# A change to a kernel

A Trainium2 kernel in raw Bass. Each change is traced through the code before it is run; then its result is given, and at the end why.

## The inputs

The reference program's inputs, by name, type and shape:

~~~text
x: float32 [4, 512, 512]
ctx_1024: float32 [4, 512, 256]
L0_attn_w_atten: float32 [1536, 512]
L0_attn_w_proj: float32 [512, 512]
L0_xattn_Wq: float32 [128, 256]
L0_xattn_bq: float32 [128]
L0_xattn_Wk: float32 [128, 256]
L0_xattn_bk: float32 [128]
L0_ffn_W_router: float32 [512, 8]
L0_ffn_We_gate: float32 [8, 512, 352]
L0_ffn_We_up: float32 [8, 512, 352]
L0_ffn_We_down: float32 [8, 352, 512]
L0_ffn_Ws_gate: float32 [512, 704]
L0_ffn_Ws_up: float32 [512, 704]
L0_ffn_Ws_down: float32 [704, 512]
~~~

## The kernel

This version passes the check below. Parts that the changes do not touch are left out, as marked.

~~~python
from contextlib import ExitStack
import numpy as np
import concourse.bass as bass
from concourse import mybir
P = 128
F32 = mybir.dt.float32
F32R = mybir.dt.float32r
I32 = mybir.dt.int32
ALU = mybir.AluOpType
ACT = mybir.ActivationFunctionType
AX_X = mybir.AxisListType.X
BATCHES, TOKENS, DIM = 4, 512, 512
CTX = 256
HEADS, HDIM = 16, 32
EXPERTS, EDIM = 8, 352
SHARED = 2
SLOTS = EXPERTS + SHARED
TT = TOKENS // P
TILES = BATCHES * TT
CC = DIM // P
GROUPS = HEADS * HDIM // P
GH = P // HDIM
STEPS = GROUPS * TT
ALL_STEPS = BATCHES * STEPS
ALL_GROUPS = BATCHES * GROUPS
LEAST = 2
ROUTED_TILES = 2 * TILES + 2 * (EXPERTS - 2)
SLOT_COLS = ROUTED_TILES + 2
# ... lines 29 to 37 left out
PLACES = STEPS * GH
FFN_PLACE = BATCHES * PLACES + 4
QUERIES, KEYS = (-1, -1, 1, 1), (3, 5, 7, 7)
# ... lines 41 to 66 stand in the diff
    project=((16, 16, 17, 17), (18, 18, 19, 19), (20, 20, 21, 21), (22, 22, 23, 23)), add_projected=(18, 20, 22, 24),
    second_stats=(19, 21, 23, 25), second_variance=(26,), attention_turn=(25, 26, 27, 27), attention_copy=(25, 26, 27, 28),
# ... lines 69 to 81 stand in the diff
        weight = sb("weight", [P, 2, TILES])
        slot_i = sb("slot_i", [P, 2, TILES], I32)
# ... lines 84 to 112 stand in the diff
        mx = sb("mx", [P, 2, GH])
        nb = sb("nb", [P, 2, GH])
        sums = sb("sums", [P, 2, GH])
        rsum = sb("rsum", [P, 2, GH])
# ... lines 117 to 123 stand in the diff
        bias_sb = sb("bias_sb", [P, 2])
        iota8 = sb("iota8", [P, TT, EXPERTS])
        power = sb("power", [P, TT])
        class Norm:
            def __init__(self, name):
# ... lines 129 to 132 left out
                self.stats_made = sem(name + "_stats_made")
                self.var_made = sem(name + "_var_made")
                self.root_made = sem(name + "_root_made")
                self.scaled = sem(name + "_scaled")
                self.turned = sem(name + "_turned")
                self.copied = sem(name + "_copied")
        norm1, norm2, norm3 = Norm("norm1"), Norm("norm2"), Norm("norm3")
# ... lines 140 to 146 stand in the diff
        a_sums = sb("a_sums", [P, TT])
        a_rsum = sb("a_rsum", [P, TT])
        r_sc = sb("r_sc", [P, TT, EXPERTS])
        r_t = sb("r_t", [P, TT, EXPERTS])
# ... lines 151 to 159 stand in the diff
        def sb(name, shape, dt=F32):
            return stack.enter_context(nc.sbuf_tensor(name, shape, dt))
        gu_raw = sb("gu_raw", [P, 2 * CC, EDIM])
        d_raw = sb("d_raw", [P, NF, DIM])
# ... lines 164 to 189 left out
        G_BANK, U_BANK, HT_BANK, Y_BANK, COUNT_BANK = 0, 1, 5, 3, 7
# ... lines 191 to 210 left out
        before = sb("before", [P, TILES + 1, EXPERTS])
# ... lines 212 to 223 left out
        ps = stack.enter_context(nc.psum_tensor("ps", [P, 8, 512], F32))
        S_BANK, T_BANK, O_BANK, QK_BANK, X_BANK = 0, 2, 4, 5, 6
        HALVES = (slice(0, TOKENS // 2), slice(TOKENS // 2, TOKENS))
        FIRST_QK_BANKS = ((QK_BANK, O_BANK), (T_BANK, T_BANK + 1))
        FIRST_VALUE_BANKS = (T_BANK, T_BANK + 1, QK_BANK, O_BANK)
        def qk_bank(G, i):
            if i and G <= GROUPS:
                return O_BANK if G == 1 else X_BANK
            return QK_BANK
        def qk_places(G):
            if G in OWN_QUERIES:
                return OWN_QUERIES[G], OWN_KEYS[G]
            return (QUERIES, KEYS) if G % GROUPS else (FIRST_QUERIES, FIRST_KEYS)
# ... lines 237 to 243 stand in the diff
        SHARED_PLACES = 1 + 3 * TILES
# ... lines 245 to 260 left out
        def group_start(G):
            b, g = divmod(G, GROUPS)
            return b * PLACES + (g - 1) * STEPS if g else (b - 1) * PLACES
# ... lines 264 to 269 left out
        def tiles_at(place, start, at):
            return [t for t, when in enumerate(at) if start + when == place]
        def cross_at(place):
            for p in range(BATCHES):
                since = place - (p + 1) * PLACES
# ... lines 275 to 280 stand in the diff
        wqk_more = sem("wqk_more")
        tables_loaded = sem("tables_loaded")
        w_loaded = sem("w_loaded")
# ... lines 284 to 286 left out
        v_mm = sem("v_mm")
        v_done = sem("v_done")
        qk_mm = sem("qk_mm")
        rope_raw = sem("rope_raw")
# ... lines 291 to 306 left out
        pv_mm = sem("pv_mm")
        yT_done = sem("yT_done")
        proj_first = sem("proj_first")
        proj_mm = sem("proj_mm")
# ... lines 311 to 320 left out
        aT_done = sem("aT_done")
        xm_mm = sem("xm_mm")
        xm_added = sem("xm_added")
        xn3_stored = sem("xn3_stored")
        xT_stored = sem("xT_stored")
        r_mm = sem("r_mm")
# ... lines 327 to 349 left out
        stored = sem("stored")
# ... lines 351 to 357 stand in the diff
            return ([gu[:, i:i + 2, :] for i in range(0, 2 * CC, 2)] +
                    [d[:, 0:NF - 1, :], d[0:HCHUNKS[-1][1], NF - 1, :]])
        WC = CC + 2
# ... lines 361 to 364 left out
            return lo, hi
# ... lines 366 to 371 stand in the diff
        block = stack.enter_context(nc.Block())
        @block.sync
        def _(sp):
            def stack_high(G, i, half=0, cols=slice(0, TOKENS), done=stacked):
                sp.wait_ge(rope_high, unit(G, i, half) + 1)
                for j in ((0, 1), (0, 2))[i]:
                    sp.dma_start(stacks[G % 2][i][j * HDIM:(j + 1) * HDIM, :, cols].bitcast(F32),
                                 rope_b[i][:, cols]).then_inc(done, 16)
            def stack_low(G, i, half=0, cols=slice(0, TOKENS), done=stacked):
                j = (2, 1)[i]
                sp.wait_ge(rope_done, unit(G, i, half) + 1)
                sp.dma_start(stacks[G % 2][i][j * HDIM:(j + 1) * HDIM, :, cols].bitcast(F32),
                             rope_a[i][:, cols]).then_inc(done, 16)
            def load_context(p):
# ... lines 386 to 399 stand in the diff
                if not isinstance(s, int) or s:
                    sp.wait_ge(lo_made, s * WC)
                f0, fn = HCHUNKS[-1]
                sp.dma_start(gu_raw[:], gu_v[:, bass.ds(s * (2 * CC), 2 * CC), :]).then_inc(raw_loaded, 16)
# ... lines 404 to 407 left out
            def load_group_weights(g, i, loaded):
# ... lines 409 to 421 stand in the diff
                    load_group_weights(g, i, wqk_more)
            for half, done in enumerate((stacked_first, stacked)):
                stack_high(0, 0, half, HALVES[half], done)
                stack_low(0, 0, half, HALVES[half], done)
            def load_tokens(j):
                t = j % TILES
                if j:
                    sp.wait_ge(shared.xT_done, j)
# ... lines 430 to 436 stand in the diff
                for G, i in units_at(place, OWN_SUM, FIRST_ROPE_SUM, ROPE_SUM):
                    stack_high(G, i)
                    stack_low(G, i)
# ... lines 440 to 460 stand in the diff
                if place == FIRST_TOKENS:
                    sp.wait_ge(xT_stored, 16 * TT * (BATCHES - 2))
# ... lines 463 to 472 stand in the diff
            store_xn3(BATCHES - 1)
            store_xT(BATCHES - 1)
            for j in range(BEFORE_LAST + 1, (BATCHES - 1) * TT):
                load_tokens(j)
            sp.wait_ge(xT_stored, 16 * TILES)
# ... lines 478 to 606 left out
        @block.scalar
# ... lines 608 to 617 stand in the diff
                    act.wait_ge(nb_done, n + 1)
                pr = probs[n % TT][:, h, 0:w]
                nc.scalar.activation(pr, pr, ACT.Exp, bias=nb[:, n % 2, h:h + 1], scale=SCALE,
                                     accum_out=sums[:, n % 2, h:h + 1]).then_inc(exp_done, 1)
            def copy_probsT(n, h):
                w = (n % TT + 1) * P
                if n >= 2 and h == 0:
                    act.wait_ge(pv_mm, n - 1)
                act.wait_ge(pT_mm, GH * n + h + 1)
                nc.scalar.copy(probsT[n % 2][:, h, 0:w], ps[:, T_BANK + h % 2, 0:w]).then_inc(pT_done, 1)
            def copy_inverse(n):
# ... lines 629 to 632 left out
                nc.scalar.copy(inverseT[:, G % 2, i * P:(i + 1) * P], ps[:, T_BANK, INVERSE_COLS[i]])\
# ... lines 634 to 639 stand in the diff
                    for i in tiles_at(since, 0, when["context_copy"]):
                        act.wait_ge(qk2_mm, 2 * p + 2)
                        nc.scalar.activation(ctx_sb[:, i, :], ps[:, X_BANK + 1 - i, :], ACT.Identity,
                                             bias=bias_sb[:, i:i + 1], scale=1.0).then_inc(qk2_done, 1)
# ... lines 644 to 650 stand in the diff
                        nc.scalar.activation(xn[:, t, :], ps[:, X_BANK + t % 2, :], ACT.Exp, bias=a_nb[:, t:t + 1],
# ... lines 652 to 665 stand in the diff
            def high_part(n, buf, i):
                src, dst = weight_chunks(gu_raw, d_raw)[i], weight_chunks(gu_hi[buf], d_hi[buf])[i]
                nc.scalar.copy(dst, src).then_inc(hi_made, 1)
            def attend(place):
# ... lines 670 to 681 left out
                for b in range(BATCHES):
                    for t in tiles_at(place, b * PLACES, value_places(b)[1]):
                        copy_values(b, t, QK_BANK if b else FIRST_VALUE_BANKS[t])
# ... lines 685 to 690 stand in the diff
                        act.wait_ge(raw_loaded, RAW)
                        act.wait_ge(s_mm, (ALL_STEPS - TT) * GH)
                    high_part(0, 0, SPLIT_PLACES.index(place))
# ... lines 694 to 697 left out
            def turn(path, j):
                if path is shared:
                    act.wait_ge(shared.x_loaded, j * 16 + 16)
                    source = shared.x[:]
                else:
                    act.wait_ge(routed.x_turned, j + 1)
                    source = ps[:, routed.xT_bank, :]
# ... lines 705 to 777 left out
        def _(pe):
# ... lines 779 to 781 left out
            pe.wait_ge(consts, 3)
# ... lines 783 to 811 stand in the diff
                else:
                    pe.wait_ge(norm3.copied, p * TT + t - 1)
                turn_tile(norm3, p, t, X_BANK + t % 2)
            def project_qk(G, i, chunks, bank, cols=slice(0, TOKENS)):
                b, g = divmod(G, GROUPS)
                if 0 in chunks and G:
                    if i:
# ... lines 819 to 834 stand in the diff
                if 0 in chunks:
                    if b == 0:
# ... lines 837 to 852 stand in the diff
                G, i = divmod(n, TT)
# ... lines 854 to 881 left out
            def weigh(n):
# ... lines 883 to 889 left out
                for j in range(i + 1):
                    v = value_tile(b, j)
                    for h in range(GH):
                        last = nc.tensor.matmul(ps[h * HDIM:(h + 1) * HDIM, O_BANK, i * P:(i + 1) * P],
# ... lines 894 to 896 left out
                last.then_inc(pv_mm, 1)
            def project_out(p, t, g):
                if g == 0:
                    if t < 2:
# ... lines 901 to 908 stand in the diff
                if g == 0:
                    out_mm.then_inc(proj_first, 1)
                if g == GROUPS - 1:
                    out_mm.then_inc(proj_mm, 1)
            def project_context(p, i):
# ... lines 914 to 923 left out
                for c in range(NCTX):
                    last = nc.tensor.matmul(ps[:, X_BANK + 1 - i, :], w[:, c, :], ctx_sb[:, c, :],
# ... lines 926 to 934 left out
            def turn_attention(p, t):
# ... lines 936 to 938 left out
                else:
                    pe.wait_ge(aT_done, p * TT + t - 1)
                for c in range(TT):
                    last = nc.tensor.transpose(ps[:, X_BANK + t % 2, c * P:(c + 1) * P],
                                               xn[:, t, c * P:(c + 1) * P], ident[:])
                last.then_inc(aT_mm, 1)
            def mix(p, t, chunks):
# ... lines 946 to 960 stand in the diff
            def router(p, t):
                if t == 0:
# ... lines 963 to 969 stand in the diff
            def cross(place):
                for p, since, when in cross_at(place):
                    for i in tiles_at(since, 0, when["context"]):
                        project_context(p, i)
                    for t in tiles_at(since, 0, when["energy"]):
# ... lines 975 to 980 left out
                    for t in tiles_at(since, 0, when["second_turn"]):
                        turn_second(p, t)
                    for t in range(TT):
                        chunks = chunks_at(since, 0, when["mix"][t])
                        if chunks:
                            mix(p, t, chunks)
                    for t in tiles_at(since, 0, when["third_turn"]):
                        turn_third(p, t)
                    for t in tiles_at(since, 0, when["router"]):
# ... lines 990 to 1014 left out
                    for t in tiles_at(place, (b - 1) * PLACES, LN1["turn"]):
# ... lines 1016 to 1131 left out
        @block.vector
# ... lines 1133 to 1139 stand in the diff
                pass_wait(dve)
                for t in range(TT):
                    nc.vector.bn_aggr(norm.mv[:, t, :], norm.stats[:, t, :]).then_inc(norm.stats_made, 1)
                dve.wait_ge(norm.stats_made, k * per + per)
                nc.vector.tensor_scalar(norm.veps[:], norm.mv[:, :, 1], EPS, None, ALU.add).then_inc(norm.var_made, 1)
# ... lines 1145 to 1152 stand in the diff
                if G:
                    dve.wait_ge(stacked_first, STACK)
                    dve.wait_ge(stacked, G * STACK)
                dve.wait_ge(qk_mm, unit(G, i, half) + 1)
                pass_wait(dve)
                nc.vector.stream_shuffle(low, raw, swap).then_inc(rope_raw, 1)
                nc.vector.tensor_tensor(high, raw, cos_sb[:, cols], ALU.mult).then_inc(rope_raw, 1)
            def rope_add(G, i, half=0, cols=slice(0, TOKENS)):
                low, high = rope_a[i][:, cols], rope_b[i][:, cols]
# ... lines 1162 to 1187 left out
            def normalise(G):
# ... lines 1189 to 1193 left out
                elif b:
                    dve.wait_ge(proj_mm, b * TT)
                pass_wait(dve)
                nc.vector.tensor_tensor(yT[:, g, :], ps[:, O_BANK, :], inverseT[:, G % 2, :], ALU.mult)\
# ... lines 1198 to 1204 stand in the diff
                if b < BATCHES:
                    start = (b - 1) * PLACES
                    for t in tiles_at(place, start, LN1["stats"]):
                        if t == 0:
                            dve.wait_ge(x_more[b - 1], 16)
                            pass_wait(dve)
                        tile_stats(norm1, b, t)
# ... lines 1212 to 1222 stand in the diff
                dve.wait_ge(e_max, p * TT + t + 1)
                nc.vector.tensor_scalar(a_nb[:, t:t + 1], a_mx[:, t:t + 1], -1.0, None, ALU.mult).then_inc(e_nb, 1)
            def divide(p, t):
# ... lines 1226 to 1228 left out
                nc.vector.tensor_scalar(xn[:, t, :], xn[:, t, :], a_rsum[:, t:t + 1], None, ALU.mult).then_inc(a_ready, 1)
            def route(b, part):
# ... lines 1231 to 1263 left out
            def cross(place):
                for p, since, when in cross_at(place):
                    for t in tiles_at(since, 0, when["energy_max"]):
                        energy_max(p, t)
                    for t in tiles_at(since, 0, when["energy_divide"]):
# ... lines 1269 to 1278 left out
                    for t in tiles_at(since, 0, when["second_scale"]):
                        dve.wait_ge(aT_mm, p * TT + t + 1)
                        scale(norm2, p, p, t)
                    for t in range(TT):
                        if since == when["add_mixed"][t]:
                            add_to_residual(p, t, xm_mm, xm_added)
                        if since == when["third_stats"][t]:
                            dve.wait_ge(xm_added, p * TT + t + 1)
                            pass_wait(dve)
                            tile_stats(norm3, p, t)
# ... lines 1289 to 1298 stand in the diff
            def low_part(n, buf, i):
                dve.wait_ge(hi_made, n * WC + (i + 1))
                src, high, dst = (weight_chunks(gu, d)[i] for gu, d in
                                  ((gu_raw, d_raw), (gu_hi[buf], d_hi[buf]), (gu_lo[buf], d_lo[buf])))
                nc.vector.tensor_tensor(dst, src, high.bitcast(F32), ALU.subtract).then_inc(lo_made, 1)
            def first_stats(half):
# ... lines 1305 to 1314 left out
                at = slice(2 * half, 2 * half + 2)
                nc.vector.tensor_scalar(norm1.veps[:, at], norm1.mv[:, at, 1], EPS, None, ALU.add).then_inc(norm1.var_made, 1)
            def attend(place):
# ... lines 1318 to 1324 left out
                if h == GH - 1 and n is not None and n % TT == TT - 1:
                    normalise(n // TT)
                for G, i in units_at(place, OWN_RAW, FIRST_ROPE_RAW, ROPE_RAW):
                    rope_products(G, i, qk_bank(G, i))
# ... lines 1329 to 1334 stand in the diff
            for path in (shared, routed):
# ... lines 1336 to 1390 left out
            def mark_lanes(part):
                at = slice(part * LANE_PART, (part + 1) * LANE_PART)
# ... lines 1393 to 1395 left out
            def turn(path, j):
                dve.wait_ge(path.xT_hi_done, j + 1)
                source = shared.x[:] if path is shared else ps[:, routed.xT_bank, :]
                buf = j % 2 if path is shared else 0
                nc.vector.tensor_tensor(path.xT_lo[buf][:], source.rearrange("p (c n) -> p c n", c=CC),
                                        path.xT_hi[buf][:].bitcast(F32), ALU.subtract).then_inc(path.xT_done, 1)
# ... lines 1402 to 1404 left out
            def hidden_low(path, j):
                dve.wait_ge(path.h_hi_done, j + 1)
                nc.vector.tensor_tensor(h_lo[:], ps[:, HT_BANK, 0:NF * P].rearrange("p (f n) -> p f n", f=NF),
# ... lines 1408 to 1413 stand in the diff
                    .then_inc(shared.y_out, 1)
# ... lines 1415 to 1558 left out
~~~

## The check

Each version is built for the chip and then run in the instruction-level simulator with its race detector on. The run must end, and the outputs must be finite and agree with the reference within bounds. A version can fail by a data race, a semaphore race, a deadlock, NaN or inf, wrong values, a read of memory that it has not written, or a refusal by the build. The simulator fills memory that was never written with NaN and refuses most reads of bytes that still belong to an earlier tile.

## Change 1, to the kernel above

~~~diff
--- before.py
+++ after.py
@@ -41,26 +41,30 @@
 ROPE_RAW, ROPE_SUM = (1, 7), (4, 9)
 FIRST_QUERIES, FIRST_KEYS = (45, 45, 46, 47), (50, 51, 51, 52)
 FIRST_ROPE_RAW, FIRST_ROPE_SUM = (47, 53), (49, 55)
-VALUES = ((-5, -5, -3, -3), (8, 9, 10, 10), (11, 12, 12, 14), (24, 24, 25, 26))
+SPLIT_WEIGHTS = (34, 44, 48, 53, 66, 72)
+VALUES = ((-5, -5, -3, -3), (9, 9, 10, 10), (11, 12, 12, 14), (24, 24, 25, 26))
 VALUE_COPIES = (-3, 10, 14, 26)
+SAME_VALUES = ((8, 9, 10, 11), (15, 15, 15, 16), (17, 17, 18, 18), (25, 26, 26, 27))
+SAME_VALUE_COPIES = (14, 16, 18, 27)
 OWN_QUERIES = {1: (1, 1, 1, 4), 2: (-2, -2, -1, 0), 3: (-11, -9, -6, -2), 4: (46, 47, 47, 48),
-               15: (-1, -1, 1, 1)}
-OWN_KEYS = {1: (3, 7, 7, 7), 2: (0, 2, 3, 3), 3: (-1, 1, 3, 3), 4: (48, 49, 51, 51), 15: (2, 2, 4, 4)}
-OWN_RAW = {1: (5, 8), 2: (0, 5), 3: (0, 7), 4: (49, 55), 15: (1, 4)}
-OWN_SUM = {1: (7, 10), 2: (3, 8), 3: (3, 9), 4: (51, 57), 15: (3, 6)}
+               10: (3, 3, 4, 4), 15: (-1, -1, 1, 1)}
+OWN_KEYS = {1: (3, 7, 7, 7), 2: (0, 2, 3, 3), 3: (-1, 1, 3, 3), 4: (48, 49, 51, 51), 10: (6, 6, 7, 7), 15: (3, 3, 4, 5)}
+OWN_RAW = {1: (5, 8), 2: (0, 5), 3: (0, 7), 4: (49, 55), 10: (4, 8), 15: (1, 5)}
+OWN_SUM = {1: (7, 10), 2: (3, 8), 3: (3, 9), 4: (51, 57), 10: (6, 10), 15: (3, 7)}
 FIRST_VALUES = ((-1, -1, -1, -1), (5, 7, 7, 9), (9, 10, 10, 10), (10, 10, 12, 13))
 FIRST_VALUE_COPIES = (-1, 10, 11, 14)
-LN1 = dict(stats=(22, 25, 27, 29), variance=(34,), scale=(37, 37, 40, 40), turn=(41, 41, 42, 42), copy=(41, 41, 43, 43))
+LN1 = dict(stats=(22, 25, 27, 29), variance=(33,), scale=(36, 36, 38, 38), turn=(40, 40, 42, 42), copy=(40, 40, 42, 42),
+           low=(41, 41, 43, 43))
 CROSS = dict(
     project=((17, 18, 19, 19), (23, 24, 25, 26), (22, 23, 25, 30), (30, 31, 31, 32)), add_projected=(20, 26, 31, 32),
-    context=(2, 9), context_copy=(7, 10),
-    energy=(11, 12, 14, 15), energy_max=(11, 12, 14, 15), energy_exp=(12, 14, 15, 21), energy_divide=(14, 18, 21, 25),
+    context=(2, 8), context_copy=(7, 9),
+    energy=(12, 13, 15, 16), energy_max=(12, 13, 15, 16), energy_exp=(14, 15, 16, 21), energy_divide=(15, 18, 21, 25),
     attention_turn=(32, 34, 34, 35), attention_copy=(33, 34, 35, 35),
-    second_stats=(23, 31, 31, 32), second_variance=(33,), second_scale=(36, 36, 37, 38), second_turn=(37, 38, 39, 39),
-    second_copy=(38, 38, 39, 39),
-    mix=((41, 42, 43, 43), (45, 46, 49, 49), (47, 47, 53, 55), (55, 55, 57, 57)), add_mixed=(44, 49, 55, 57),
-    third_stats=(45, 51, 55, 58), third_variance=(59,), third_scale=(60, 60, 60, 63), third_turn=(61, 61, 62, 65),
-    third_copy=(61, 62, 63, 64), store=(63,), store_turned=(67,), router=(67, 67, 69, 70), route=(71, 72, 87))
+    second_stats=(23, 31, 31, 32), second_variance=(33,), second_scale=(36, 36, 37, 38), second_turn=(40, 41, 42, 43),
+    second_copy=(40, 41, 42, 43),
+    mix=((44, 44, 45, 45), (46, 46, 49, 49), (47, 47, 53, 55), (55, 55, 57, 57)), add_mixed=(46, 49, 55, 57),
+    third_stats=(47, 51, 55, 58), third_variance=(59,), third_scale=(60, 60, 60, 63), third_turn=(61, 61, 62, 65),
+    third_copy=(61, 62, 63, 64), store_mixed=(59,), store=(63,), store_turned=(67,), router=(67, 67, 69, 70), route=(71, 72, 87))
 LAST_CROSS = dict(
     CROSS, context=(2, 7), context_copy=(7, 9), energy=(10, 11, 14, 15), energy_max=(10, 11, 14, 15),
     energy_exp=(12, 14, 15, 16), energy_divide=(14, 18, 19, 20),
@@ -69,13 +73,19 @@
     second_scale=(28, 28, 29, 29), second_turn=(30, 30, 31, 31), second_copy=(30, 31, 31, 32),
     mix=((33, 33, 34, 34), (35, 35, 36, 36), (37, 37, 38, 38), (39, 39, 40, 40)), add_mixed=(35, 37, 39, 41),
     third_stats=(36, 38, 40, 42), third_variance=(43,), third_scale=(45, 45, 46, 46), third_turn=(47, 47, 48, 48),
-    third_copy=(47, 48, 48, 49), router=(50, 50, 51, 51), route=(52, 53, 54))
+    third_copy=(47, 48, 48, 49), store_mixed=(), router=(50, 50, 51, 51), route=(52, 53, 54))
 def build(nc, x, ctxT, waT, wpT, wqT, wkT, bq, bk, wr, we, cosT, sinT, out):
     with ExitStack() as stack:
         def sb(name, shape, dt=F32):
             return stack.enter_context(nc.sbuf_tensor(name, shape, dt))
         def sem(name):
             return stack.enter_context(nc.semaphore(name))
+        def under(name, shape, dt=F32):
+            with ExitStack() as at:
+                return at.enter_context(nc.sbuf_tensor(name, shape, dt))
+        with ExitStack() as low:
+            xnT_low = low.enter_context(nc.sbuf_tensor("xnT_low", [P, CC, TOKENS], F32R))
+            wqk_low = [low.enter_context(nc.sbuf_tensor(f"wqk_low{g}", [P, CC, 2 * P], F32R)) for g in range(GROUPS)]
         acc = sb("acc", [P, TILES, DIM])
         ident = sb("ident", [P, P])
         onehot = sb("onehot", [P, 2, TILES, EXPERTS])
@@ -84,29 +94,35 @@
         first_i = sb("first_i", [P, EXPERTS + 1], I32)
         xn3_d = nc.dram_tensor("xn3_d", [BATCHES * TOKENS, DIM], F32).ap()
         xT_d = nc.dram_tensor("xT_d", [TILES, P, CC, P], F32).ap()
+        mixed_d = nc.dram_tensor("mixed_d", [(BATCHES - 1) * TOKENS, DIM], F32).ap()
         y_d = nc.dram_tensor("y_d", [ROUTED_TILES * P, DIM], F32).ap()
         attention = stack.enter_context(ExitStack())
         def sb(name, shape, dt=F32):
             return attention.enter_context(nc.sbuf_tensor(name, shape, dt))
         cos_sb = sb("cos_sb", [P, TOKENS])
         sin_sb = sb("sin_sb", [P, TOKENS])
-        xnT = sb("xnT", [P, CC, TOKENS])
+        xnT = under("xnT", [P, CC, TOKENS])
+        xnT_high = sb("xnT_high", [P, CC, TOKENS], F32R)
         rope_a = [sb(f"rope_a{i}", [P, TOKENS]) for i in range(2)]
         rope_b = [sb(f"rope_b{i}", [P, TOKENS]) for i in range(2)]
         assert (2 + CC + 4) * TOKENS >= 2 * CC * EDIM + NF * DIM
         def stack_slot(slot):
             return [sb(f"{name}{slot}", [3 * HDIM, GH, TOKENS], F32R) for name in ("qs", "ks")]
         def group_weights(g):
-            return sb(f"wqk{g}", [P, CC, 2 * P])
+            raw = under(f"wqk{g}", [P, CC, 2 * P])
+            return raw, sb(f"wqk_high{g}", [P, CC, 2 * P], F32R)
         stacks = [stack_slot(0), None]
-        wv_sb = sb("wv_sb", [P, CC, DIM])
-        wqk = [None] * GROUPS
-        wqk[3], wqk[2] = group_weights(3), group_weights(2)
+        wv_sb = under("wv_sb", [P, CC, DIM])
+        wv_high = sb("wv_high", [P, CC, DIM], F32R)
+        wqk, wqk_high = [None] * GROUPS, [None] * GROUPS
+        for g in (3, 2):
+            wqk[g], wqk_high[g] = group_weights(g)
         v_sb = sb("v_sb", [P, TT, DIM])
         assert WEIGH_LAG == TT
         probs = [sb(f"probs{i}", [P, GH, (i + 1) * P]) for i in range(2)]
         mask = sb("mask", [P, TOKENS])
-        wqk[1], wqk[0] = group_weights(1), group_weights(0)
+        for g in (1, 0):
+            wqk[g], wqk_high[g] = group_weights(g)
         stacks[1] = stack_slot(1)
         probs += [sb(f"probs{i}", [P, GH, (i + 1) * P]) for i in range(2, TT)]
         probsT = [sb(f"probsT{i}", [P, GH, (TT - 1 + i) * P]) for i in range(2)]
@@ -117,7 +133,7 @@
         inverse = sb("inverse", [P, 2, P])
         inverseT = sb("inverseT", [P, 2, TOKENS])
         ctx_sb = sb("ctx_sb", [P, CTX // P, TOKENS])
-        wp_sb = sb("wp_sb", [P, CC, DIM])
+        wv_low = sb("wv_low", [P, CC, DIM], F32R)
         wq_sb = sb("wq_sb", [P, CTX // P, P])
         wk_sb = sb("wk_sb", [P, CTX // P, P])
         wr_sb = sb("wr_sb", [P, CC, EXPERTS])
@@ -140,7 +156,7 @@
         xn = sb("xn", [P, TT, DIM])
         attT = sb("attT", [P, TT, DIM])
         yT = sb("yT", [P, GROUPS, TOKENS])
-        xn_xT = sb("xn_xT", [P, CC, TOKENS])
+        xn_xT = sb("xn_xT", [P, TT, CC, P])
         silu_unused = sb("silu_unused", [P, 1])
         a_mx = sb("a_mx", [P, TT])
         a_nb = sb("a_nb", [P, TT])
@@ -151,9 +167,17 @@
         r_m = sb("r_m", [P, TT])
         r_oh = sb("r_oh", [P, TT, EXPERTS])
         attention.close()
+        RES = (BATCHES - 1) * TT
+        def weight_pieces():
+            values = [tuple(w[:, c:c + 2, :] for w in (wv_sb, wv_high, wv_low)) for c in (0, 2)]
+            groups = [(wqk[g][:], wqk_high[g][:], wqk_low[g][:]) for g in range(GROUPS)]
+            return [groups[0]] + values + groups[1:]
+        def raw_x(t):
+            return xn_xT[:, t, :, :].rearrange("p c n -> p (c n)")
+        wp_sb = attT
         def value_tile(b, t):
-            if b == 1:
-                return acc[:, (BATCHES - 1) * TT + t, :].rearrange("p (g n) -> p g n", g=GROUPS)
+            if b == 0:
+                return xn[:, t, :].rearrange("p (g n) -> p g n", g=GROUPS)
             if b == 3:
                 return wqk[t // 2][:, (t % 2) * 2:(t % 2) * 2 + 2, :].rearrange("p a (g n) -> p (a g) n", n=P)
             return v_sb[:, t, :].rearrange("p (g n) -> p g n", g=GROUPS)
@@ -237,7 +261,16 @@
         def unit(G, i, half=0):
             return 2 * G + i + 2 if G else 2 * half + i
         def value_places(b):
+            if b == 2:
+                return SAME_VALUES, SAME_VALUE_COPIES
             return (FIRST_VALUES, FIRST_VALUE_COPIES) if b == 0 else (VALUES, VALUE_COPIES)
+        WEIGHTS_SPLIT = {0: 1, 1: 4, 2: 5, 3: 6}
+        def first_bank(b, t):
+            if b == 0:
+                return X_BANK + t % 2
+            return X_BANK if t % 2 else QK_BANK
+        def second_bank(p, t):
+            return X_BANK + (t % 2 if p == BATCHES - 1 else 1)
         SPLIT_PLACES = tuple((BATCHES - 1) * PLACES + at for at in (54, 56, 58, 60, 62, 64))
         CONSTS, LANE_PART = 7, 4
         WARM = 13
@@ -275,6 +308,14 @@
                 if since >= 0:
                     yield p, since, LAST_CROSS if p == BATCHES - 1 else CROSS
         x_loaded = [sem(f"x_loaded{t}") for t in range(TT)]
+        wp_loaded = sem("wp_loaded")
+        residual_loaded = sem("residual_loaded")
+        mixed_stored = sem("mixed_stored")
+        acc_loaded = sem("acc_loaded")
+        xnT_low_done = sem("xnT_low_done")
+        w_high = sem("w_high")
+        w_low = sem("w_low")
+        w_split = sem("w_split")
         x_more = [sem(f"x_more{b}") for b in range(1, BATCHES)]
         wqk_loaded = [sem("wq_loaded"), sem("wk_loaded")]
         wv_loaded = sem("wv_loaded")
@@ -351,7 +392,7 @@
         waited = sem("waited")
         def pass_wait(eng):
             eng.nop().then_inc(waited, 1)
-        W_LOADS = 6
+        W_LOADS = 5
         STACK = 2 * 3 * 16
         ROUTER_LINKS = 19
         def weight_chunks(gu, d):
@@ -366,6 +407,7 @@
         x_v = x.rearrange("(b t p) d -> b p t d", p=P, t=TT)
         out_v = out.rearrange("(t p) d -> p t d", p=P)
         xn3_v = xn3_d.rearrange("(t p) d -> p t d", p=P)
+        mixed_v = mixed_d.rearrange("(t p) d -> p t d", p=P)
         xT_v = xT_d.rearrange("t p c n -> p t c n")
         ctx_v = ctxT.rearrange("b (c p) n -> p (b c) n", p=P)
         NCTX = CTX // P
@@ -386,14 +428,30 @@
                 sp.wait_ge(e_mm, p * TT)
                 sp.dma_start(ctx_sb[:], ctx_v[:, p * NCTX:(p + 1) * NCTX, :]).then_inc(ctx_loaded, 16)
             def load_x(b):
-                sp.dma_start(acc[:, b * TT:(b + 1) * TT, :], x_v[b]).then_inc(x_more[b - 1], 16)
+                sp.wait_ge(norm1.turned, b * TT)
+                if b >= 3:
+                    sp.wait_ge(r_mm, b - 2)
+                    sp.wait_ge(xT_stored, 16 * TT * (b - 2))
+                sp.dma_start(xn_xT[:].rearrange("p t c n -> p t (c n)"), x_v[b]).then_inc(x_more[b - 1], 16)
+            def load_residual(p):
+                if p:
+                    sp.wait_ge(norm3.scaled, p * TT)
+                    sp.wait_ge(mixed_stored, p * 16)
+                sp.dma_start(acc[:, RES:RES + TT, :], x_v[p]).then_inc(residual_loaded, 16)
+            def load_projection(p):
+                if p:
+                    sp.wait_ge(xm_mm, p * TT)
+                sp.dma_start(wp_sb[:], wpT.rearrange("(c p) n -> p c n", p=P)).then_inc(wp_loaded, 16)
+            def store_mixed(p):
+                sp.wait_ge(xm_added, p * TT + TT)
+                sp.dma_start(mixed_v[:, p * TT:(p + 1) * TT, :], acc[:, RES:RES + TT, :]).then_inc(mixed_stored, 16)
             def store_xn3(p):
                 sp.wait_ge(norm3.scaled, p * TT + TT)
                 sp.dma_start(xn3_v[:, p * TT:(p + 1) * TT, :], xn[:]).then_inc(xn3_stored, 16)
             def store_xT(p):
                 sp.wait_ge(norm3.copied, p * TT + TT)
                 for t in range(TT):
-                    sp.dma_start(xT_v[:, p * TT + t, :, :], xn_xT[:, :, t * P:(t + 1) * P]).then_inc(xT_stored, 16)
+                    sp.dma_start(xT_v[:, p * TT + t, :, :], xn_xT[:, t, :, :]).then_inc(xT_stored, 16)
             gu_v = we[0:GU_SIZE].rearrange("(r p n) -> p r n", p=P, n=EDIM)
             d_v = we[GU_SIZE:GU_SIZE + D_SIZE].rearrange("(r n) -> r n", n=DIM)
             def load_weights(s):
@@ -409,13 +467,13 @@
                 col = i * DIM + g * P
                 sp.dma_start(wqk[g][:, :, i * P:(i + 1) * P], wa_v[:, :, col:col + P]).then_inc(loaded, 16)
             for t in range(TT // 2):
-                sp.dma_start(acc[:, t, :], x_v[0][:, t, :]).then_inc(x_loaded[t], 16)
+                sp.dma_start(raw_x(t), x_v[0][:, t, :]).then_inc(x_loaded[t], 16)
             for i in range(2):
                 load_group_weights(0, i, wqk_loaded[i])
             sp.dma_start(cos_sb[:], cosT).then_inc(tables_loaded, 16)
             sp.dma_start(sin_sb[:], sinT).then_inc(tables_loaded, 16)
             for t in range(TT // 2, TT):
-                sp.dma_start(acc[:, t, :], x_v[0][:, t, :]).then_inc(x_loaded[t], 16)
+                sp.dma_start(raw_x(t), x_v[0][:, t, :]).then_inc(x_loaded[t], 16)
             sp.dma_start(wv_sb[:], wa_v[:, :, 2 * DIM:3 * DIM]).then_inc(wv_loaded, 16)
             for g in range(1, GROUPS):
                 for i in range(2):
@@ -430,7 +488,7 @@
                 sp.dma_start(shared.x[:].rearrange("p (c n) -> p c n", c=CC), xT_v[:, t, :, :])\
                     .then_inc(shared.x_loaded, 16)
             BEFORE_LAST = 8
-            X3_PLACE = 2 * PLACES + 18
+            RAW_X, RESIDUAL, LOAD_ACC = 10, 5, (BATCHES - 1) * PLACES + 48
             FIRST_TOKENS = (BATCHES - 1) * PLACES + 56
             WEIGHTS_PLACE = group_start(ALL_GROUPS - 1) + ROPE_SUM[1]
             for place in range(FFN_PLACE):
@@ -440,21 +498,25 @@
                 if place == group_start(1) + OWN_SUM[1][1]:
                     load_x(1)
                 if place == group_start(2) + OWN_SUM[2][1]:
-                    for dst, src in ((wp_sb[:], wpT.rearrange("(c p) n -> p c n", p=P)),
-                                     (wq_sb[:], wqT.rearrange("(c p) n -> p c n", p=P)),
+                    for dst, src in ((wq_sb[:], wqT.rearrange("(c p) n -> p c n", p=P)),
                                      (wk_sb[:], wkT.rearrange("(c p) n -> p c n", p=P)),
                                      (wr_sb[:], wr.rearrange("(c p) n -> p c n", p=P)),
                                      (bias_sb[:, 0:1], bq), (bias_sb[:, 1:2], bk)):
                         sp.dma_start(dst, src).then_inc(w_loaded, 16)
                     load_context(0)
-                if place == group_start(3) + OWN_SUM[3][1]:
-                    load_x(2)
                 b, at = divmod(place, PLACES)
                 if at == CROSS["energy"][-1] + 1 and 0 < b < BATCHES:
                     load_context(b)
-                if place == X3_PLACE:
-                    sp.wait_ge(pv_mm, 2 * STEPS)
-                    load_x(3)
+                if at == RAW_X and 0 < b < BATCHES - 1:
+                    load_x(b + 1)
+                if at == RESIDUAL and 0 < b <= BATCHES:
+                    load_projection(b - 1)
+                    load_residual(b - 1)
+                if place == LOAD_ACC:
+                    sp.wait_ge(qk_mm, unit(ALL_GROUPS - 1, 1) + 1)
+                    sp.wait_ge(v_mm, TILES)
+                    sp.wait_ge(mixed_stored, 16 * (BATCHES - 2))
+                    sp.dma_start(acc[:, 0:2 * TT, :], mixed_v[:, 0:2 * TT, :]).then_inc(acc_loaded, 16)
                 if place == WEIGHTS_PLACE:
                     sp.wait_ge(stacked, ALL_GROUPS * STACK)
                     load_weights(0)
@@ -463,10 +525,15 @@
                     sp.wait_ge(pv_mm, (BATCHES - 1) * STEPS)
                     load_tokens(0)
                 for p, since, when in cross_at(place):
+                    if since in when["store_mixed"]:
+                        store_mixed(p)
                     if since in when["store"]:
                         store_xn3(p)
                     if since in when["store_turned"]:
                         store_xT(p)
+            load_projection(BATCHES - 1)
+            load_residual(BATCHES - 1)
+            sp.dma_start(acc[:, 2 * TT:RES, :], mixed_v[:, 2 * TT:RES, :]).then_inc(acc_loaded, 16)
             load_weights(1)
             for j in range(1, BEFORE_LAST + 1):
                 load_tokens(j)
@@ -608,10 +675,18 @@
         def _(act):
             def copy_turned(norm, k, t, dst, bank):
                 act.wait_ge(norm.turned, k * TT + t + 1)
-                nc.scalar.copy(dst[:, :, t * P:(t + 1) * P],
-                               ps[:, bank, :].rearrange("p (c n) -> p c n", c=CC)).then_inc(norm.copied, 1)
+                nc.scalar.copy(dst, ps[:, bank, :].rearrange("p (c n) -> p c n", c=CC)).then_inc(norm.copied, 1)
             def copy_first_turned(b, t):
-                copy_turned(norm1, b, t, xnT, X_BANK + t % 2 if t % 2 or b == 0 else QK_BANK)
+                dst = xnT_high if b else xnT
+                copy_turned(norm1, b, t, dst[:, :, t * P:(t + 1) * P], first_bank(b, t))
+            pieces = weight_pieces()
+            def weight_high(k):
+                raw, high, low = pieces[k]
+                nc.scalar.copy(low, raw).then_inc(w_high, 1)
+            def weight_rounded(k):
+                raw, high, low = pieces[k]
+                act.wait_ge(w_low, k + 1)
+                nc.scalar.copy(high, raw).then_inc(w_split, 1)
             def exponentials(n, h):
                 w = (n % TT + 1) * P
                 if h == 0:
@@ -634,6 +709,8 @@
                     .then_inc(inverse_done, 1)
             def copy_values(b, t, bank):
                 act.wait_ge(v_mm, b * TT + t + 1)
+                if b == 2:
+                    act.wait_ge(pv_mm, b * STEPS)
                 nc.scalar.copy(value_tile(b, t), ps[:, bank, :].rearrange("p (g n) -> p g n", g=GROUPS)).then_inc(v_done, 1)
             def cross(place):
                 for p, since, when in cross_at(place):
@@ -644,7 +721,7 @@
                     for t in tiles_at(since, 0, when["energy_exp"]):
                         act.wait_ge(e_nb, p * TT + t + 1)
                         if p == 0:
-                            act.wait_ge(norm1.turned, TT + t + 1)
+                            act.wait_ge(pv_mm, STEPS)
                         else:
                             act.wait_ge(norm3.turned, (p - 1) * TT + t + 1)
                             act.wait_ge(xn3_stored, 16 * p)
@@ -652,14 +729,17 @@
                                              scale=1.0, accum_out=a_sums[:, t:t + 1]).then_inc(e_exp, 1)
                     for t in tiles_at(since, 0, when["attention_copy"]):
                         act.wait_ge(aT_mm, p * TT + t + 1)
+                        act.wait_ge(proj_mm, p * TT + TT)
                         nc.scalar.copy(attT[:, :, t * P:(t + 1) * P],
                                        ps[:, X_BANK + t % 2, :].rearrange("p (c n) -> p c n", c=TT)).then_inc(aT_done, 1)
                     for t in tiles_at(since, 0, when["second_copy"]):
                         if p:
                             act.wait_ge(xT_stored, 16 * TT * p)
-                        copy_turned(norm2, p, t, xn_xT, X_BANK + t % 2)
+                        if p + 2 < BATCHES:
+                            act.wait_ge(norm1.turned, (p + 2) * TT + t + 1)
+                        copy_turned(norm2, p, t, xn_xT[:, t, :, :], second_bank(p, t))
                     for t in tiles_at(since, 0, when["third_copy"]):
-                        copy_turned(norm3, p, t, xn_xT, X_BANK + t % 2)
+                        copy_turned(norm3, p, t, xn_xT[:, t, :, :], X_BANK + t % 2)
                     if since == when["route"][0]:
                         act.wait_ge(r_shift, p + 1)
                         nc.scalar.activation(r_sc[:], r_t[:], ACT.Exp).then_inc(r_exp, 1)
@@ -685,6 +765,11 @@
                 for b in range(1, BATCHES):
                     for t in tiles_at(place, (b - 1) * PLACES, LN1["copy"]):
                         copy_first_turned(b, t)
+                for k, at in enumerate(SPLIT_WEIGHTS):
+                    if place == at:
+                        weight_high(k)
+                    if place == at + 2:
+                        weight_rounded(k)
                 cross(place)
                 if place in SPLIT_PLACES:
                     if place == SPLIT_PLACES[0]:
@@ -783,29 +868,29 @@
             def turn_tile(norm, k, t, bank):
                 pe.wait_ge(norm.scaled, k * TT + t + 1)
                 for c in range(CC):
-                    last = nc.tensor.transpose(ps[:, bank, c * P:(c + 1) * P], xn[:, t, c * P:(c + 1) * P], ident[:])
+                    part = xn_xT[:, t, c, :] if norm is norm1 else xn[:, t, c * P:(c + 1) * P]
+                    last = nc.tensor.transpose(ps[:, bank, c * P:(c + 1) * P], part, ident[:])
                 last.then_inc(norm.turned, 1)
             def turn_first(b, t):
                 if t == 0:
                     pe.wait_ge(rope_raw, 2 * unit(GROUPS * b - 1, 1) + 2)
-                    bank = QK_BANK
                 elif t == 1:
                     if b >= 2:
-                        pe.wait_ge(norm2.copied, (b - 2) * TT + TT)
-                    bank = X_BANK + 1
-                elif t == 2:
-                    pe.wait_ge(norm1.copied, b * TT + 1)
-                    bank = QK_BANK
+                        pe.wait_ge(aT_done, (b - 2) * TT + 3)
                 else:
-                    pe.wait_ge(norm1.copied, b * TT + 2)
-                    bank = X_BANK + 1
-                turn_tile(norm1, b, t, bank)
+                    pe.wait_ge(xnT_low_done, (b - 1) * TT + t - 1)
+                turn_tile(norm1, b, t, first_bank(b, t))
             def turn_second(p, t):
-                if t < 2:
+                if p < BATCHES - 1:
+                    if t == 0:
+                        pe.wait_ge(aT_done, p * TT + TT)
+                    else:
+                        pe.wait_ge(norm2.copied, p * TT + t)
+                elif t < 2:
                     pe.wait_ge(aT_done, p * TT + t + 3)
                 else:
                     pe.wait_ge(norm2.copied, p * TT + t - 1)
-                turn_tile(norm2, p, t, X_BANK + t % 2)
+                turn_tile(norm2, p, t, second_bank(p, t))
             def turn_third(p, t):
                 if t < 2:
                     pe.wait_ge(xm_added, p * TT + t + 3)
@@ -819,16 +904,24 @@
                         before = (G - 1, 1) if bank == X_BANK else (0, 1) if bank == O_BANK else (G, 0)
                         pe.wait_ge(rope_raw, 2 * unit(*before) + 2)
                     elif g == 0:
-                        pe.wait_ge(norm1.copied, b * TT + TT)
+                        pe.wait_ge(xnT_low_done, (b - 1) * TT + TT)
                     elif G == 1:
                         pe.wait_ge(rope_raw, 2 * unit(0, 0) + 2)
+                    elif b == 2 and g == 1:
+                        pe.wait_ge(rope_raw, 2 * unit(G - 1, 1) + 2)
                     else:
                         pe.wait_ge(v_done, b * TT + (1, 3, 4)[g - 1])
                         if b == 0:
                             pe.wait_ge(rope_raw, 2 * unit(G - 1, 0) + 2)
+                if 0 in chunks and b:
+                    pe.wait_ge(w_split, WEIGHTS_SPLIT[g])
+                at = slice(i * P, (i + 1) * P)
+                high, low = wqk_high[g], wqk_low[g]
+                products = ((high, xnT_high), (high, xnT_low), (low, xnT_high)) if b else ((wqk[g], xnT),)
                 for c in chunks:
-                    last = nc.tensor.matmul(ps[:, bank, cols], wqk[g][:, c, i * P:(i + 1) * P], xnT[:, c, cols],
-                                            start=(c == 0), stop=(c == CC - 1))
+                    for k, (w, xT) in enumerate(products):
+                        last = nc.tensor.matmul(ps[:, bank, cols], w[:, c, at], xT[:, c, cols],
+                                                start=(c == 0 and k == 0), stop=(c == CC - 1 and k == len(products) - 1))
                 if CC - 1 in chunks:
                     last.then_inc(qk_mm, 1)
             def values(b, t, chunks, bank=QK_BANK):
@@ -837,16 +930,21 @@
                         before = (unit(0, 0, 1), unit(0, 1, 1), unit(1, 0), unit(1, 1))[t]
                         pe.wait_ge(rope_raw, 2 * before + 2)
                     elif t == 0:
-                        pe.wait_ge(rope_raw, 2 * unit(GROUPS * b, 1) + 2)
+                        pe.wait_ge(rope_raw, 2 * unit(GROUPS * b + (b == 2), 1) + 2)
+                        pe.wait_ge(w_split, 3)
+                    elif t == 1 and b == 2:
+                        pe.wait_ge(v_done, b * TT + 1)
                     elif t == 1:
                         pe.wait_ge(rope_raw, 2 * unit(GROUPS * b + 1, 1) + 2)
                     elif t == 2:
                         pe.wait_ge(v_done, b * TT + 2)
                     else:
                         pe.wait_ge(rope_raw, 2 * unit(GROUPS * b + 2, 1) + 2)
+                products = ((xnT_high, wv_high), (xnT_low, wv_high), (xnT_high, wv_low)) if b else ((xnT, wv_sb),)
                 for c in chunks:
-                    v = nc.tensor.matmul(ps[:, bank, :], xnT[:, c, t * P:(t + 1) * P],
-                                         wv_sb[:, c, :], start=(c == 0), stop=(c == CC - 1))
+                    for k, (xT, w) in enumerate(products):
+                        v = nc.tensor.matmul(ps[:, bank, :], xT[:, c, t * P:(t + 1) * P], w[:, c, :],
+                                             start=(c == 0 and k == 0), stop=(c == CC - 1 and k == len(products) - 1))
                 if CC - 1 in chunks:
                     v.then_inc(v_mm, 1)
             def scores(n, h):
@@ -901,8 +999,8 @@
                         pe.wait_ge(e_exp, p * TT + t + 3)
                     else:
                         pe.wait_ge(proj_added, p * TT + t - 1)
-                    if p == 0 and t == 0:
-                        pe.wait_ge(w_loaded, 16 * W_LOADS)
+                    if t == 0:
+                        pe.wait_ge(wp_loaded, 16 * (p + 1))
                 pe.wait_ge(yT_done, p * GROUPS + g + 1)
                 out_mm = nc.tensor.matmul(ps[:, X_BANK + t % 2, :], yT[:, g, t * P:(t + 1) * P], wp_sb[:, g, :],
                                           start=(g == 0), stop=(g == GROUPS - 1))
@@ -946,15 +1044,15 @@
                 if 0 in chunks:
                     if t == 0:
                         pe.wait_ge(aT_done, p * TT + TT)
-                        pe.wait_ge(norm2.copied, p * TT + 3)
+                        pe.wait_ge(norm2.copied, p * TT + (1 if p < BATCHES - 1 else 3))
+                        if p + 2 < BATCHES:
+                            pe.wait_ge(xnT_low_done, (p + 2) * TT)
                     elif t == 1:
                         pe.wait_ge(norm2.copied, p * TT + TT)
-                        if p + 2 < BATCHES:
-                            pe.wait_ge(norm1.copied, (p + 2) * TT + TT)
                     else:
                         pe.wait_ge(xm_added, p * TT + t - 1)
                 for c in chunks:
-                    last = nc.tensor.matmul(ps[:, X_BANK + t % 2, :], xn_xT[:, c, t * P:(t + 1) * P], attT[:, c, :],
+                    last = nc.tensor.matmul(ps[:, X_BANK + t % 2, :], xn_xT[:, t, c, :], attT[:, c, :],
                                             start=(c == 0), stop=(c == TT - 1))
                 if TT - 1 in chunks:
                     last.then_inc(xm_mm, 1)
@@ -963,7 +1061,7 @@
                     pe.wait_ge(norm3.copied, p * TT + TT)
                 for c in range(CC):
                     last = nc.tensor.matmul(ps[:, X_BANK, t * EXPERTS:(t + 1) * EXPERTS],
-                                            xn_xT[:, c, t * P:(t + 1) * P], wr_sb[:, c, :],
+                                            xn_xT[:, t, c, :], wr_sb[:, c, :],
                                             start=(c == 0), stop=(c == CC - 1))
                 if t == TT - 1:
                     last.then_inc(r_mm, 1)
@@ -1133,7 +1231,8 @@
         def _(dve):
             dve.wait_ge(consts, 3)
             def tile_stats(norm, b, t):
-                nc.vector.bn_stats(norm.stats[:, t, :], acc[:, b * TT + t, :]).then_inc(norm.stats_made, 1)
+                source = raw_x(t) if norm is norm1 else acc[:, RES + t, :]
+                nc.vector.bn_stats(norm.stats[:, t, :], source).then_inc(norm.stats_made, 1)
             def variances(norm, k):
                 per = 2 * TT
                 dve.wait_ge(norm.stats_made, k * per + TT)
@@ -1145,8 +1244,10 @@
             def scale(norm, k, b, t):
                 if t == 0:
                     dve.wait_ge(norm.root_made, k + 1 + (norm is norm1 and k > 0))
-                nc.vector.tensor_scalar(xn[:, t, :], acc[:, b * TT + t, :], norm.mv[:, t, 0:1], norm.rstd[:, t:t + 1],
+                source, dst = (raw_x(t), raw_x(t)) if norm is norm1 else (acc[:, RES + t, :], xn[:, t, :])
+                nc.vector.tensor_scalar(dst, source, norm.mv[:, t, 0:1], norm.rstd[:, t:t + 1],
                                         ALU.subtract, ALU.mult).then_inc(norm.scaled, 1)
+            pieces = weight_pieces()
             swap = [i ^ GH for i in range(32)]
             def rope_products(G, i, bank, half=0, cols=slice(0, TOKENS)):
                 raw, low, high = ps[:, bank, cols], rope_a[i][:, cols], rope_b[i][:, cols]
@@ -1198,7 +1299,10 @@
                     .then_inc(yT_done, 1)
             def add_to_residual(p, t, ready, added):
                 dve.wait_ge(ready, p * TT + t + 1)
-                nc.vector.tensor_tensor(acc[:, p * TT + t, :], acc[:, p * TT + t, :], ps[:, X_BANK + t % 2, :], ALU.add)\
+                if t == 0:
+                    dve.wait_ge(residual_loaded, 16 * (p + 1))
+                at = acc[:, RES + t, :]
+                nc.vector.tensor_tensor(at, at, ps[:, X_BANK + t % 2, :], ALU.add)\
                     .then_inc(added, 1)
             def first_norm(place):
                 b = place // PLACES + 1
@@ -1212,11 +1316,12 @@
                     if place - start in LN1["variance"]:
                         variances(norm1, b)
                     for t in tiles_at(place, start, LN1["scale"]):
-                        if b == 1:
-                            dve.wait_ge(norm1.turned, t + 1)
-                        else:
-                            dve.wait_ge(norm2.turned, (b - 2) * TT + t + 1)
                         scale(norm1, b, b, t)
+                    for t in tiles_at(place, start, LN1["low"]):
+                        dve.wait_ge(norm1.copied, b * TT + t + 1)
+                        cols = slice(t * P, (t + 1) * P)
+                        nc.vector.tensor_tensor(xnT_low[:, :, cols], ps[:, first_bank(b, t), :].rearrange("p (c n) -> p c n", c=CC),
+                                                xnT_high[:, :, cols].bitcast(F32), ALU.subtract).then_inc(xnT_low_done, 1)
             def energy_max(p, t):
                 dve.wait_ge(e_mm, p * TT + t + 1)
                 nc.vector.tensor_reduce(a_mx[:, t:t + 1], ps[:, X_BANK + t % 2, :], AX_X, ALU.max).then_inc(e_max, 1)
@@ -1289,10 +1394,7 @@
                     if since in when["third_variance"]:
                         variances(norm3, p)
                     for t in tiles_at(since, 0, when["third_scale"]):
-                        if p + 2 < BATCHES:
-                            dve.wait_ge(norm1.turned, (p + 2) * TT + t + 1)
-                        else:
-                            dve.wait_ge(norm2.turned, p * TT + t + 1)
+                        dve.wait_ge(norm2.turned, p * TT + t + 1)
                         scale(norm3, p, p, t)
                     if since in when["route"]:
                         route(p, when["route"].index(since))
@@ -1329,6 +1431,11 @@
                 for G, i in units_at(place, OWN_SUM, FIRST_ROPE_SUM, ROPE_SUM):
                     rope_add(G, i)
                 first_norm(place)
+                if place - 1 in SPLIT_WEIGHTS:
+                    k = SPLIT_WEIGHTS.index(place - 1)
+                    raw, high, low = pieces[k]
+                    dve.wait_ge(w_high, k + 1)
+                    nc.vector.tensor_tensor(low, raw, low.bitcast(F32), ALU.subtract).then_inc(w_low, 1)
                 cross(place)
                 if place - 1 in SPLIT_PLACES:
                     low_part(0, 0, SPLIT_PLACES.index(place - 1))
@@ -1408,6 +1515,8 @@
                                         h_hi[:].bitcast(F32), ALU.subtract).then_inc(path.hT_done, 1)
             def add_shared(j):
                 dve.wait_ge(shared.y_mm, j + 1)
+                if j == 0:
+                    dve.wait_ge(acc_loaded, 32)
                 if j >= TILES:
                     dve.wait_ge(shared.y_out, j - TILES + 2)
                 nc.vector.tensor_tensor(acc[:, j % TILES, :], acc[:, j % TILES, :], ps[:, Y_BANK, :], ALU.add)\
~~~

### Trace

1. Diff in order.
   - Constants: `SPLIT_WEIGHTS`, `SAME_VALUES`, group 10's own places, and new LN1 and CROSS places.
   - Buffers: `xnT_low` and `wqk_low` go below `acc`. Raw `xnT`, `wqk`, `wv_sb` share bytes with F32R `_high` twins. `wv_low` replaces `wp_sb`, and `wp_sb` becomes `attT`. `xn_xT` is laid out per tile and also holds raw x. Batch 0 values go to `xn`.
   - SP: `load_x`, `load_residual`, `load_projection`, `store_mixed` and two `acc` reloads.
   - ACT and DVE: weight split, `xnT_low`, changed waits.
   - PE: three-product matmuls, new bank choices and waits.
   - `W_LOADS` goes from 6 to 5, and `add_shared` waits on `acc_loaded`.

2. Space under `acc`. `xnT_low` takes 4·512·4 = 8 KiB per partition and the four `wqk_low` take 4 KiB each, 24 KiB together. `acc` is 32 KiB, so they cover tiles 0 to 11. `RES` = 12, so the residual in tiles 12..15 is clear of them. `wv_low` has the 8 KiB that `wp_sb` had. The twins take their raw buffers' bytes, so no space is added.

3. Do the weight splits come in time, and do they spoil raw weights? ACT writes rounded raw into `low` at place k, DVE subtracts at k+1 after `w_high`, and ACT rounds raw in place at k+2 after `w_low`. Piece 0 is done at 36 and group 4 starts at 46 (`w_split` 1). Pieces 1 and 2 are done at 50 and batch 1 values start at 64-5=59 (`w_split` 3). Group 1 is done at 55 and G=5 starts at 63 (4). Group 2 is done at 68 and G=6 starts at 79 (5). Group 3 is done at 74 and G=7 starts at 95 (6). Batch 0's last reads are group 3 keys at 35 and values at 13, before their pieces are rewritten. Every new F32R operand is written by a ScalarE or VectorE instruction into an F32R tensor.

4. `xnT_high` overwrites `xnT`. Batch 1 copies start at place 40, and the last batch 0 matmul is at 32+3=35. Batch 2 starts at 104 against G=7 keys at 103. Batch 3 starts at 168 against G=11 keys at 167. `turn_first` t=0 follows these on PE, and the Trainium skill's TensorE page states that matmuls complete in program order. The copy waits `norm1.turned`, and the low part waits `norm1.copied`. That closes both halves.

5. PSUM banks in the norm1 turn. Even tiles use `QK_BANK` and odd ones `X_BANK`. Tile 0 waits `rope_raw` of the previous batch's last keys. Tile 1 waits `aT_done (b-2)*TT+3`, the copy of attention tile 2 out of `X_BANK`. Tiles 2 and 3 wait `xnT_low_done` t-1 of the batch, the DVE read that comes after the ACT read. Its count is (b-1)·4+t+1, so mix t=0 waiting `(p+2)*TT` means all four of batch p+2. G=4 i=1 uses `X_BANK` too, and G=4 i=0 earlier on PE waited for `xnT_low_done` 4. No two engines meet in a bank.

6. Norm2 for p<3 uses only `X_BANK+1`. Tile 0 waits `aT_done` 4p+4, and later ones wait the previous copy. Mix t=0 in `X_BANK` needs only tile 0 copied; mix t=1 waits all four. For p=3 the banks alternate and mix t=0 waits three copies, with tile 2 the last in `X_BANK`.

7. `xn_xT` carries raw x, then norm2, then norm3. `load_x(2)` at 74 waits `norm1.turned` 8. Norm2 copy p=0 tile t waits `norm1.turned` 8+t+1, so raw x is consumed. Can this lock? Second turn t=1 at 41 needs copy 0, which needs turn 9 at place 40. Second turn 3 at 43 needs copy 2, which needs turn 11 at 42. First turn 2 at 42 needs low 0 at 41. All point backwards. `load_x(3)` at 138 waits `r_mm` 1 and `xT_stored` 64; the router runs at 131..134 and the store is issued at 131. For p=2 no raw load follows, and `norm2.turned` comes after router p=1 on PE.

8. Batch values. Batch 0 in `xn` is overwritten by `energy_exp` p=0, which waits `pv_mm` 16 at place 78. Batch 2 shares `v_sb` with batch 1, and its copy at 142 waits `pv_mm` 32. Could ACT stall there while PE needs ACT to reach `weigh(31)`? With `WEIGH_LAG` = 4, `weigh(31)` belongs to step 35, places 140..143; the exact place is in left-out lines. Both waits sit at offset 14 of a batch, so they stand or fall together, and nothing printed puts the weigh later. This is left as a risk.

9. Batch 2 schedule. Values t=0 at 136 wait `rope_raw` of G=9 keys (DVE place 135). Tile 1 at 143 waits `v_done` 9, copied at 142. Tile 2 at 145 waits `v_done` 10, and G=10 at 147 waits 11, copied at 146. Tile 3 at 153 waits G=10 keys' raw at 152, and G=11 at 159 waits 12, copied at 155. G=9 waits G=8's raw instead of a value copy, since values now follow it. All consistent. Batch 3 writes `wqk[0]` from 189, after G=12, and `wqk[1]` from 206, after G=13 keys at 199.

10. `attT` as `wp_sb`. The load for p waits `xm_mm` 4p, `project_out` waits `wp_loaded` 16(p+1), and `attention_copy` waits `proj_mm` 4p+4. Projection ends at 32 with the copy at 33, or at 23 with the copy at 25 in the last cross. `w_loaded` now has five DMAs against `W_LOADS` 5. The wait dropped from `project_out` at 17 came after `project_context` at 2 already read `wq_sb`; that reader's own wait is in left-out lines.

11. Residual. `load_residual(p)` waits `norm3.scaled` 4p and `mixed_stored` 16p, and the store waits `xm_added` 4p+4. `load_residual(3)` falls after the loop because place 261 exceeds `FFN_PLACE` 260, and it waits `mixed_stored` 48; that also covers the reload of tiles 8..11. The first reload at 240 waits `qk_mm` 34, equal to 4+30 units, plus all values, so every low operand has been read. `add_shared(0)` waits `acc_loaded` 32 for both loads. DRAM read after write is closed by completion counts, which the DMA page requires.

12. Norm1 variance moves to 33, beside norm2's. DVE issues both before any scale at 36, so either order of roots can proceed. Context i=1 moved from 9 to 8 while the copy at 7 waits for it; the wait ahead shortens. Route of the previous batch is at 135 and context i=1 at 136, so `X_BANK` can be drained.

13. Precision: high·high, high·low and low·high leave only a low·low term, and start and stop flags frame one group per bank.

14. Weighing: no printed line gives a fault. The riskiest new access is the norm2 copy onto raw x in `xn_xT`, closed by `act.wait_ge(norm1.turned, (p + 2) * TT + t + 1)`. The remaining doubt is the `pv_mm` wait at offset 14, a possible deadlock. The forecast is a pass.

Verdict before the run: it passes the check (chance of passing: 77 in 100).

### Result

The version passed the check. It also gave the right result on a Trainium2 chip.

## Why change 1 passed

A near version deadlocked:

~~~text
DeadlockException: Deadlock detected!
simulate(): machine quiescent with 27 timeline(s) still parked — deadlock:
  core 0 I-10402: parked on SemWait { wait: SyncWait { sync_type: semaphore, id: 202, ant_name: Some("xm_added"), wait_mode: sem_ge_imm, wait_value: Some(1), wait_reg: None }, receive_overhead_ns: 11 }
  core 0 I-1417: parked on SemWait { wait: SyncWait { sync_type: semaphore, id: 178, ant_name: Some("nb_done"), wait_mode: sem_ge_imm, wait_value: Some(28), wait_reg: None }, receive_overhead_ns: 8 }
[cut]
~~~

From that version to this one:

~~~diff
--- before.py
+++ after.py
@@ -64,5 +64,5 @@
     second_copy=(40, 41, 42, 43),
     mix=((44, 44, 45, 45), (46, 46, 49, 49), (47, 47, 53, 55), (55, 55, 57, 57)), add_mixed=(46, 49, 55, 57),
-    third_stats=(45, 51, 55, 58), third_variance=(59,), third_scale=(60, 60, 60, 63), third_turn=(61, 61, 62, 65),
+    third_stats=(47, 51, 55, 58), third_variance=(59,), third_scale=(60, 60, 60, 63), third_turn=(61, 61, 62, 65),
     third_copy=(61, 62, 63, 64), store_mixed=(59,), store=(63,), store_turned=(67,), router=(67, 67, 69, 70), route=(71, 72, 87))
 LAST_CROSS = dict(
@@ -908,4 +908,6 @@
                     elif G == 1:
                         pe.wait_ge(rope_raw, 2 * unit(0, 0) + 2)
+                    elif b == 2 and g == 1:
+                        pe.wait_ge(rope_raw, 2 * unit(G - 1, 1) + 2)
                     else:
                         pe.wait_ge(v_done, b * TT + (1, 3, 4)[g - 1])
~~~

The riskiest spot is DVE waiting on its own later work. The change moves the first `add_mixed` place from 44 to 46. In DVE's `cross`, `add_to_residual` increments `xm_added`, and `third_stats` for tile t waits `xm_added` at `p * TT + t + 1`. Here `third_stats=(47, 51, 55, 58)` against `add_mixed=(46, 49, 55, 57)` puts every add first; at 55 the loop body issues the add before the stats.

The near version kept 45. At place 64+45=109 DVE waits for `xm_added` 1, which only its own add at 110 can give. The message shows a wait on `xm_added` 1. It names no engine, so this is likely DVE, though PE's mix of tile 2 waits for the same value. ACT parked on `nb_done` 28 is step 27, places 108 to 111, which fits a DVE stopped at 109.

The second difference removes another cycle; it was not run alone. Without it, G=9 queries at place 127 would wait for `v_done` 9, while PE issues that value tile only from 136. Now they wait for G=8's `rope_raw`.

The deciding rule comes from the code: an in-order engine stream cannot pass a wait met only by its own later instruction.

The trace in hindsight. The forecast was right, but the trace never compared `third_stats` with `add_mixed`, the order behind the near version's message. Step 9 did reach the other guard: "G=9 waits G=8's raw instead of a value copy, since values now follow it". Steps 8 and 10 rested on left-out lines: the exact place of `weigh(31)`, and the reader's wait for `wq_sb`. The pass settles both for the simulator: the `pv_mm` 32 wait at place 142 does not lock, and the context weights are loaded in time. The correct result on the chip is a separate observation.

To carry over. When a retimed schedule table moves a producer to a later place, compare it with every consumer place, above all a consumer on the same engine that waits on the producer's semaphore. When values move behind a group's projection, check that this group's wait no longer asks for their copy.
